# A change to a kernel

A Trainium2 kernel in raw Bass. Each change is traced through the code before it is run; then its result is given, and at the end why.

## The inputs

From the reference program:

~~~python
kernel_name = 'mk_prb_d1_jaxref_r8_4991f8'
~~~

The reference program's inputs, by name, type and shape:

~~~text
L0_attn_x: float32 [4, 512, 128]
L0_attn_A_log: float32 [64]
L0_attn_WB: float32 [64, 128]
L0_attn_bB: float32 [64]
L0_attn_WC: float32 [64, 128]
L0_attn_bC: float32 [64]
L0_attn_Wd: float32 [1, 128]
L0_attn_bd: float32 [1]
L0_attn_Wo: float32 [128, 64]
L0_attn_bo: float32 [128]
L0_ffn_input_ids: int32 [2, 64]
L0_ffn_gate_w: float32 [16, 128]
L0_ffn_gate_b: float32 [16]
L0_ffn_w13: float32 [16, 128, 128]
L0_ffn_w2: float32 [16, 128, 64]
L0_ffn_w13_s: float32 [128, 128]
L0_ffn_w2_s: float32 [128, 64]
~~~

## The kernel

This version passes the check below. Parts that the changes do not touch are left out, as marked.

~~~python
from contextlib import ExitStack
import numpy as np
import concourse.bass as bass
from concourse import mybir
F32 = mybir.dt.float32
F32R = mybir.dt.float32r
BF16 = mybir.dt.bfloat16
ALU = mybir.AluOpType
ACT = mybir.ActivationFunctionType
AX_X = mybir.AxisListType.X
P = 128
BATCH, SEQ, D = 4, 512, 128
STATES = 64
EXPERTS, INTER, TOPK = 16, 64, 4
ROUTE_SCALE = 2.5
ATTN_EPS, LN_EPS = 1e-6, 1e-5
TILE = SEQ
TILES = BATCH
SUB = TILE // P
BLOCKS = TILES * SUB
PAIRS = EXPERTS // 2
STEPS = PAIRS + 1
GROUPS = BATCH // 2
ROUTE = EXPERTS + 2
PARTS = 3
ROW = EXPERTS + 1
KSEL = PARTS * ROW
TAKEN = -3.0e38
FILLER = -2.0e38
WIDE = EXPERTS + 8 - TOPK
C_ROUTE = 0
C_UP = C_ROUTE + ROUTE
C_SHARED = C_UP + PAIRS * 256
C_B = C_SHARED + 256
C_DOWN = C_B + 256
C_TAIL = C_DOWN + PAIRS * 128
C_END = C_TAIL + 256
LOADS = [(0, C_UP + 256), (C_UP + 256, C_UP + 4 * 256), (C_UP + 4 * 256, C_DOWN), (C_DOWN, C_END)]
PIECES = [(0, C_UP + 256)] + [(C_UP + 256 * e, C_UP + 256 * (e + 1)) for e in range(1, PAIRS)] + [
    (C_SHARED, C_DOWN), (C_DOWN, C_DOWN + 512), (C_DOWN + 512, C_TAIL), (C_TAIL, C_END)]
V_ALOG, V_BB, V_BO, V_BD, V_GB = 0, 1, 2, 3, 4
V_END = V_GB + EXPERTS
SELECTORS = PAIRS + 2
SILU_BUFS = 3
V_BUFS = 18
H_BUFS = 3
SPLIT_BUFS = 4
TAILS = [((1, 6), 0), ((2, 3), 1), ((3, 1), 2), ((3, 5), 3)]
LEAD = 2
def piece_of(column):
    return next(n for n, (a, b) in enumerate(PIECES) if a <= column < b)
def load_of(piece):
    return next(n for n, (a, b) in enumerate(LOADS) if a <= PIECES[piece][0] < b)
DOWNS = [(b, e) for b in range(TILES) for e in range(PAIRS)]
for after, b in TAILS:
    DOWNS.insert(DOWNS.index(after) + 1, (b, PAIRS))
LAST_OF = [max(p for p, (tile, _) in enumerate(DOWNS) if tile == b) for b in range(TILES)]
FIRST_OF = [min(p for p, (tile, _) in enumerate(DOWNS) if tile == b) for b in range(TILES)]
START = """
stats0 split0 norm0 stats1 turn0 split1 norm1 up0 split2 stats2 turn1 up1 norm2 split3 up2 stats3 turn2 split4 up3
norm3 split5 up4 turn3 logits0 logits1 up5 split6 logits2 split7 up6 logits3 up7 consts0 split8 route0 up8 route1
up9 route2 split9 up10 route3 up11 route4 split10 up12 route5 up13 route6 split11 up14 route7 up15 soft0 route8 up16 soft1 route9
up17 soft2 route10 spread0"""
ATTENTION = ["delta0 delta1 decay0 bproj0 bproj1 attn0", "attn1 attn2", "attn3 attn4", "attn5 attn6", "attn7", "attn8",
             "attn10 attn11", "attn12 attn13", "attn14 attn15", "attn16", "attn17", "attn18"]
def make_plan():
    plan = [(x.rstrip("0123456789"), int(x[len(x.rstrip("0123456789")):])) for x in START.split()]
    attention = [x.split() for x in ATTENTION]
    down, cast = 0, 0
    total = TILES * STEPS
    first_up = 1 + max(n for what, n in plan if what == "up")
    for j in range(first_up, total + 1):
        if j < total:
            plan.append(("up", j))
        if attention:
            plan += [(x.rstrip("0123456789"), int(x[len(x.rstrip("0123456789")):])) for x in attention.pop(0)]
        upto = (j - first_up + 1) * total // (total - first_up) if j < total else total
        while down < upto:
            while cast < min(total, down + 1 + LEAD) and (DOWNS[cast][0] * STEPS + DOWNS[cast][1] < j or j == total):
                plan.append(("cast", cast))
                cast += 1
            if down == cast:
                break
            plan.append(("down", down))
            if down in LAST_OF:
                plan.append(("out", LAST_OF.index(down)))
            down += 1
    assert not attention
    assert down == total
    for b in range(TILES):
        assert plan.index(("attn", 10 * (b // 2) + 8)) < plan.index(("cast", DOWNS.index((b, PAIRS))))
    ahead = 0
    for what, n in plan:
        ahead += what == "up" and n % STEPS < PAIRS
        ahead -= what == "cast" and DOWNS[n][1] < PAIRS
        assert ahead <= V_BUFS
    return plan
def build(nc, x_rows, x_cols, weights, vectors, sel, ident, out):
    plan = make_plan()
    with ExitStack() as ctx:
        def sb(name, shape, dt=F32):
            return ctx.enter_context(nc.sbuf_tensor(name, shape, dt))
        def sem(name):
            return ctx.enter_context(nc.semaphore(name))
        xr = sb("xr", [P, BLOCKS, D])
        xt = sb("xt", [P, BATCH * SEQ])
        w = sb("w", [P, C_END])
        wh = sb("wh", [P, C_END], F32R)
        wl = sb("wl", [P, C_END], F32R)
        vec = sb("vec", [P, V_END])
        sels = sb("sels", [KSEL, SELECTORS, P], BF16)
        idf = sb("idf", [P, P])
# ... lines 113 to 120 left out
        xh = sb("xh", [P, BATCH * SEQ], F32R)
        xl = sb("xl", [P, BATCH * SEQ], F32R)
# ... lines 123 to 132 left out
        a_neg = sb("a_neg", [P, 1])
        a_eps = sb("a_eps", [P, 1])
        a_rec = sb("a_rec", [P, 1])
        bb_rec = sb("bb_rec", [P, 1])
        lexp = sb("lexp", [P, BLOCKS, EXPERTS])
        lexp1 = sb("lexp1", [P, BLOCKS, EXPERTS])
        scores = sb("scores", [P, BLOCKS, EXPERTS])
        biased = sb("biased", [P, BLOCKS, WIDE])
        top8 = sb("top8", [P, BLOCKS, 8])
# ... lines 142 to 156 left out
        tail = sb("tail", [P, TILES, TILE])
        sels_in = tail[0:KSEL, 0:3, :].rearrange("k t n -> k (t n)")[:, 0:SELECTORS * P].rearrange(
            "k (s n) -> k s n", s=SELECTORS)
        ones = sb("ones", [P, TILE])
        zeros = sb("zeros", [P, TILE])
        da = sb("da", [P, GROUPS, TILE])
        ct = sb("ct", [P, GROUPS, TILE + 1])
        ct_eps = sb("ct_eps", [P, GROUPS, TILE])
        ct_rec = sb("ct_rec", [P, GROUPS, TILE])
        bs = sb("bs", [P, GROUPS, TILE])
        db = sb("db", [P, GROUPS, TILE])
        z, s, state = ct_eps, da, bs
        y = sb("y", [P, 2, TILE])
        def bank(name):
            return ctx.enter_context(nc.psum_tensor(name, [P, TILE], F32))
        gate_ps = [bank("gate0"), bank("gate1")]
        up_ps = [bank("up0"), bank("up1")]
        cast_ps = bank("cast")
        y_ps = [bank("y0"), bank("y1")]
        misc_ps = bank("misc")
        turn_ps = [y_ps[0], y_ps[1], cast_ps, y_ps[0]]
        logits = misc_ps[:, 0:BLOCKS * ROUTE].rearrange("p (q r) -> p q r", r=ROUTE)
        spread_ps = [y_ps[1], misc_ps]
        pair_ps = [y_ps[1], misc_ps]
        consts_done = sem("consts_done")
        x_in = [sem(f"x_in{b}") for b in range(TILES)]
        w_in = [sem(f"w_in{n}") for n in range(len(LOADS))]
        const_in = sem("const_in")
        xt_in = sem("xt_in")
# ... lines 186 to 193 left out
        xl_done = sem("xl_done")
        wh_done = sem("wh_done")
        wl_done = sem("wl_done")
        logits_done = sem("logits_done")
        zb_done = sem("zb_done")
        exp_done = sem("exp_done")
# ... lines 200 to 202 left out
        routed_done = sem("routed_done")
        a_done = sem("a_done")
        spread_done = sem("spread_done")
        routed_t_done = sem("routed_t_done")
        delta_done = sem("delta_done")
        da_done = sem("da_done")
        b_done = sem("b_done")
        bs_done = sem("bs_done")
        ct_done = sem("ct_done")
        ct_eps_done = sem("ct_eps_done")
        db_done = sem("db_done")
        rec_done = sem("rec_done")
# ... lines 215 to 217 left out
        attn_done = sem("attn_done")
# ... lines 219 to 224 left out
        hl_done = sem("hl_done")
        down_done = sem("down_done")
        y_done = sem("y_done")
        y_out = [sem("y_out0"), sem("y_out1")]
        block = ctx.enter_context(nc.Block())
        def position(i):
            return DOWNS.index(divmod(i, PAIRS))
        def cols(b):
            return slice(b * TILE, (b + 1) * TILE)
        def shared_half(b):
            return slice(64, 128) if b % 2 == 0 else slice(0, 64)
        def attn_half(b):
            return slice(0, 64) if b % 2 == 0 else slice(64, 128)
        @block.sync
        def _(sp):
            sp.dma_start(xr[:, 0:SUB, :], x_rows[:, 0:SUB, :]).then_inc(x_in[0], 16)
            for b in range(1, TILES):
                sp.dma_start(xr[:, b * SUB:(b + 1) * SUB, :],
                             x_rows[:, b * SUB:(b + 1) * SUB, :]).then_inc(x_in[b], 16)
                if b == 1:
                    sp.dma_start(vec[:], vectors).then_inc(const_in, 16)
                    sp.dma_start(sels_in, sel).then_inc(const_in, 16)
            sp.dma_start(xt[:], x_cols).then_inc(xt_in, 16)
            for b in range(TILES):
                sp.wait_ge(y_done, b + 1)
                sp.dma_start(out[:, cols(b)], y[:, b % 2, :]).then_inc(y_out[b % 2], 16)
            for n in range(2):
                sp.wait_ge(y_out[n], 16 * TILES // 2)
        @block.gpsimd
        def _(pool):
            steps = [0]
            def link(ins):
                steps[0] += 1
                ins.then_inc(pool_step, 1)
                pool.wait_ge(pool_step, steps[0])
            pool.memset(minus_half[:], -0.5).then_inc(filled, 1)
            pool.memset(ones[:], 1.0).then_inc(filled, 1)
            pool.memset(zeros[:], 0.0).then_inc(filled, 1)
            pool.memset(ct[:, :, 0:1], 1.0).then_inc(filled, 1)
            pool.memset(biased[:, :, EXPERTS:WIDE], FILLER).then_inc(filled, 1)
            pool.wait_ge(filled, 5)
            for what, n in plan:
                if what == "stats":
                    q = slice(n * SUB, (n + 1) * SUB)
                    pool.wait_ge(var_done, n + 1)
                    pool.tensor_tensor(rstd[:, q], var_eps[:, q], minus_half[:], ALU.pow).then_inc(rstd_done, 1)
                if what == "split":
                    a, b = PIECES[n]
                    pool.wait_ge(wh_done, n + 1)
                    pool.tensor_tensor(wl[:, a:b], w[:, a:b], wh[:, a:b].bitcast(F32),
                                       ALU.subtract).then_inc(wl_done, 1)
                if what == "attn" and n % 10 == 1:
                    g = n // 10
                    pool.wait_ge(ct_done, g + 1)
                    pool.tensor_scalar(ct_eps[:, g, :], ct[:, g, 0:TILE], ATTN_EPS, 1.0, ALU.add,
                                       ALU.mult).then_inc(ct_eps_done, 1)
                if what == "attn" and n % 10 == 6:
                    g = n // 10
                    pool.wait_ge(rec_done, 4 * (g + 1))
                    pool.wait_ge(db_done, g + 1)
                    pool.tensor_tensor(z[:, g, :], db[:, g, :], ct_rec[:, g, :], ALU.mult).then_inc(z_done, 1)
                if what == "attn" and n % 10 == 7:
                    g = n // 10
                    pool.wait_ge(s_done, g + 1)
                    pool.tensor_tensor(state[:, g, :], ct[:, g, 0:TILE], s[:, g, :],
                                       ALU.mult).then_inc(state_done, 1)
                if what == "cast":
                    b, e = DOWNS[n]
                    pool.wait_ge(hh_done, n + 1)
                    if n >= SPLIT_BUFS:
                        pool.wait_ge(down_done, n - SPLIT_BUFS + 1)
                    src = h[:, (b * PAIRS + e) % H_BUFS, :] if e < PAIRS else tail[:, b, :]
                    pool.tensor_tensor(hl[:, n % SPLIT_BUFS, :], src, hh[:, n % SPLIT_BUFS, :].bitcast(F32),
                                       ALU.subtract).then_inc(hl_done, 1)
        @block.scalar
        def _(act):
            steps = [0]
            def link(ins):
                steps[0] += 1
                ins.then_inc(act_step, 1)
                act.wait_ge(act_step, steps[0])
            for n, (a, b) in enumerate(LOADS):
                act.dma_start(w[:, a:b], weights[:, a:b]).then_inc(w_in[n], 16)
                if n == 0:
                    act.dma_start(idf[:], ident).then_inc(const_in, 16)
            act.preload_act_table_set("silu_and_others")
            for what, n in plan:
                if what == "norm" and n > 0:
                    act.wait_ge(shift_done, n)
                    for q in range(n * SUB, (n + 1) * SUB):
                        last = act.activation(xr[:, q, :], xr[:, q, :], ACT.Identity, bias=shift[:, q:q + 1],
                                              scale=rstd[:, q:q + 1])
                    last.then_inc(norm_act, 1)
                if what == "split":
                    a, b = PIECES[n]
                    act.wait_ge(w_in[load_of(n)], 16)
                    act.activation(wh[:, a:b], w[:, a:b], ACT.Copy).then_inc(wh_done, 1)
                if what == "consts":
                    act.wait_ge(const_in, 48)
                    act.activation(sels[:], sels_in, ACT.Copy).then_inc(consts_done, 1)
                    act.activation(idb[:], idf[:], ACT.Copy).then_inc(consts_done, 1)
                if what == "turn":
                    act.wait_ge(turned, n + 1)
                    act.activation(xh[:, cols(n)], turn_ps[n][:], ACT.Copy).then_inc(xh_done, 1)
                if what == "route" and n == 0:
                    act.preload_act_table_set("natural_log_exp_and_others")
                    act.wait_ge(zb_done, 1)
                    act.activation(lexp[:], logits[:, :, 0:EXPERTS], ACT.Exp, scale=-1.0).then_inc(exp_done, 1)
                    link(act.activation(zabs[:], zb[:], ACT.Abs))
                    link(act.activation(zexp[:], zabs[:], ACT.Exp, scale=-1.0))
                    act.activation(zln[:], zexp[:], ACT.Ln, bias=1.0).then_inc(exp_done, 1)
                    act.preload_act_table_set("silu_and_others")
                if what == "spread":
                    for m in range(2):
                        act.wait_ge(spread_done, m + 1)
                        act.activation(routed_t[:, 2 * m * TILE:(2 * m + 2) * TILE],
                                       spread_ps[m][:].bitcast(BF16)[0:KSEL, :], ACT.Copy).then_inc(routed_t_done, 1)
                if what == "decay":
                    act.preload_act_table_set("natural_log_exp_and_others")
                    act.wait_ge(a_done, 1)
                    for g in range(GROUPS):
                        act.wait_ge(delta_done, g + 1)
                        act.activation(da[:, g, :], pair_ps[g][:], ACT.Exp, scale=a_neg[:, 0:1]).then_inc(da_done, 1)
                    act.preload_act_table_set("silu_and_others")
                if what == "bproj":
                    act.wait_ge(b_done, n + 1)
                    act.activation(bs[:, n, :], pair_ps[n][:], ACT.Identity, bias=bb_rec[:, 0:1],
                                   scale=a_rec[:, 0:1]).then_inc(bs_done, 1)
                if what == "up":
                    b, e = divmod(n, STEPS)
                    act.wait_ge(up_done, n + 1)
                    if n >= SILU_BUFS:
                        act.wait_ge(v_done, n - SILU_BUFS + 1)
                    if e < PAIRS:
                        act.activation(silu[:, n % SILU_BUFS, :], gate_ps[n % 2][:], ACT.Silu).then_inc(silu_done, 1)
                    else:
                        act.activation(silu[shared_half(b), n % SILU_BUFS, :], gate_ps[n % 2][attn_half(b), :],
                                       ACT.Silu).then_inc(silu_done, 1)
                if what == "cast":
# ... lines 364 to 366 left out
                    else:
                        act.wait_ge(v_done, b * STEPS + STEPS)
                        act.wait_ge(attn_done, b + 1)
                    if n >= SPLIT_BUFS:
                        act.wait_ge(down_done, n - SPLIT_BUFS + 1)
                    src = h[:, (b * PAIRS + e) % H_BUFS, :] if e < PAIRS else tail[:, b, :]
                    act.activation(hh[:, n % SPLIT_BUFS, :], src, ACT.Copy).then_inc(hh_done, 1)
        @block.vector
        def _(dve):
            steps = [0]
            def link(ins):
                steps[0] += 1
                ins.then_inc(dve_step, 1)
                dve.wait_ge(dve_step, steps[0])
            for what, n in plan:
                if what == "stats":
                    dve.wait_ge(x_in[n], 16)
                    qs = range(n * SUB, (n + 1) * SUB)
                    for q in qs:
# ... lines 386 to 394 left out
                if what == "norm" and n == 0:
                    dve.wait_ge(rstd_done, 1)
                    dve.wait_ge(var_done, 1)
                    for q in range(SUB):
                        last = dve.tensor_scalar(xr[:, q, :], xr[:, q, :], neg_mean[:, q:q + 1],
                                                 rstd[:, q:q + 1], ALU.add, ALU.mult)
                    last.then_inc(norm_done, 1)
                if what == "norm" and n > 0:
                    q = slice(n * SUB, (n + 1) * SUB)
                    dve.wait_ge(rstd_done, n + 1)
                    dve.tensor_tensor(shift[:, q], neg_mean[:, q], rstd[:, q], ALU.mult).then_inc(shift_done, 1)
                if what == "turn":
                    dve.wait_ge(xh_done, n + 1)
                    dve.tensor_tensor(xl[:, cols(n)], turn_ps[n][:], xh[:, cols(n)].bitcast(F32),
                                      ALU.subtract).then_inc(xl_done, 1)
                if what == "route" and n == 0:
                    dve.wait_ge(const_in, 48)
                    dve.wait_ge(logits_done, TILES)
                    dve.wait_ge(filled, 5)
                    dve.tensor_copy(zb[:, BLOCKS:BLOCKS + 1], vec[:, V_ALOG:V_ALOG + 1])
                    dve.tensor_scalar(zb[:, 0:BLOCKS], logits[:, :, EXPERTS], vec[:, V_BD:V_BD + 1], None,
                                      ALU.add).then_inc(zb_done, 1)
                if what == "route" and n == 1:
                    dve.wait_ge(exp_done, 1)
                    link(dve.tensor_scalar(lexp1[:], lexp[:], 1.0, None, ALU.add))
                if what == "route" and n in (1, 2):
# ... lines 421 to 445 left out
                if what == "soft" and n == 0:
                    dve.wait_ge(exp_done, 2)
                    link(dve.tensor_scalar(zexp1[:], zexp[:], 1.0, None, ALU.add))
                    link(dve.scalar_tensor_tensor(out=zlost[:], in0=zexp1[:], scalar=1.0, in1=zexp[:],
# ... lines 450 to 452 left out
                if what == "soft" and n == 1:
                    link(dve.tensor_tensor(zlog1p[:], zln[:], zfix[:], ALU.subtract))
                    link(dve.scalar_tensor_tensor(out=softplus[:], in0=zb[:], scalar=0.0, in1=zlog1p[:], op0=ALU.max,
                                                  op1=ALU.add))
                    link(dve.tensor_copy(routed[:, :, EXPERTS], softplus[:, 0:BLOCKS]))
                if what == "soft" and n == 2:
                    link(dve.tensor_scalar(a_neg[:], softplus[:, BLOCKS:BLOCKS + 1], -1.0, None, ALU.mult))
                    link(dve.tensor_scalar(a_eps[:], a_neg[:], ATTN_EPS, None, ALU.add))
                    link(dve.reciprocal(a_rec[:], a_eps[:]))
                    dve.tensor_tensor(bb_rec[:], vec[:, V_BB:V_BB + 1], a_rec[:], ALU.mult).then_inc(a_done, 1)
                if what == "route" and n == 9:
                    link(dve.tensor_copy(routed16[:, :, 0, :], routed[:]))
                    link(dve.tensor_tensor(rest1[:], routed[:], routed16[:, :, 0, :], ALU.subtract))
                    link(dve.tensor_copy(routed16[:, :, 1, :], rest1[:]))
                if what == "route" and n == 10:
                    link(dve.tensor_tensor(rest2[:], rest1[:], routed16[:, :, 1, :], ALU.subtract))
                    dve.tensor_copy(routed16[:, :, 2, :], rest2[:]).then_inc(routed_done, 1)
                if what == "attn":
                    g, part = divmod(n, 10)
                    if part == 0:
                        dve.wait_ge(da_done, g + 1)
                        dve.tensor_tensor_scan(ct[:, g, 1:TILE + 1], da[:, g, :], zeros[:], 1.0, ALU.mult,
                                               ALU.add).then_inc(ct_done, 1)
                    if part == 1:
                        dve.wait_ge(bs_done, g + 1)
                        dve.scalar_tensor_tensor(out=db[:, g, :], in0=da[:, g, :], scalar=1.0, in1=bs[:, g, :],
                                                 op0=ALU.subtract, op1=ALU.mult).then_inc(db_done, 1)
                    if 2 <= part < 6:
                        c = slice((part - 2) * P, (part - 1) * P)
                        dve.wait_ge(ct_eps_done, g + 1)
                        dve.reciprocal(ct_rec[:, g, c], ct_eps[:, g, c]).then_inc(rec_done, 1)
                    if part == 7:
                        dve.wait_ge(z_done, g + 1)
                        dve.tensor_tensor_scan(s[:, g, :], ones[:], z[:, g, :], 0.0, ALU.mult,
                                               ALU.add).then_inc(s_done, 1)
                    if part == 8:
                        dve.wait_ge(state_done, g + 1)
                        for b in (2 * g, 2 * g + 1):
                            half = attn_half(b)
                            dve.wait_ge(consts_done, 1)
                            dve.tensor_tensor(tail[half, b, :], ct[half, g, 0:TILE], state[half, g, :],
                                              ALU.mult).then_inc(attn_done, 1)
                if what == "up":
                    b, e = divmod(n, STEPS)
                    dve.wait_ge(silu_done, n + 1)
                    if e < PAIRS:
                        dve.tensor_tensor(v[:, (b * PAIRS + e) % V_BUFS, :], silu[:, n % SILU_BUFS, :],
                                          up_ps[n % 2][:], ALU.mult).then_inc(v_done, 1)
                    else:
                        half = shared_half(b)
                        dve.wait_ge(consts_done, 1)
                        dve.tensor_tensor(tail[half, b, :], silu[half, n % SILU_BUFS, :], gate_ps[n % 2][half, :],
                                          ALU.mult).then_inc(v_done, 1)
                if what == "cast" and DOWNS[n][1] < PAIRS:
                    b, e = DOWNS[n]
# ... lines 508 to 512 left out
                    dve.tensor_tensor(h[:, i % H_BUFS, :], v[:, i % V_BUFS, :], cast_ps[:],
                                      ALU.mult).then_inc(h_done, 1)
                if what == "out":
                    dve.wait_ge(down_done, LAST_OF[n] + 1)
                    dve.wait_ge(xt_in, 16)
                    if n >= 2:
                        dve.wait_ge(y_out[n % 2], 16 * (n // 2))
                    dve.scalar_tensor_tensor(out=y[:, n % 2, :], in0=y_ps[n % 2][:], scalar=vec[:, V_BO:V_BO + 1],
                                             in1=xt[:, cols(n)], op0=ALU.add, op1=ALU.add).then_inc(y_done, 1)
        @block.tensor
        def _(pe):
            def product(dst, column, width, moving, first=True, last=True, lo_moving=None):
                h_, l_ = wh[:, column:column + width], wl[:, column:column + width]
                pe.matmul(dst, h_, moving, start=first, stop=False)
                pe.matmul(dst, l_, moving, start=False, stop=False)
                return pe.matmul(dst, h_, lo_moving, start=False, stop=last)
            for what, n in plan:
                if what == "turn":
                    if n == 0:
                        pe.wait_ge(const_in, 48)
                        pe.wait_ge(norm_done, 1)
                    else:
                        pe.wait_ge(norm_act, n)
                    if n == 3:
                        pe.wait_ge(xl_done, 1)
                    for q in range(SUB):
                        last = pe.transpose(turn_ps[n][:, q * P:(q + 1) * P], xr[:, n * SUB + q, :], idf[:])
                    last.then_inc(turned, 1)
                if what == "logits":
                    pe.wait_ge(xl_done, n + 1)
                    pe.wait_ge(wl_done, 1)
                    r = slice(C_ROUTE, C_ROUTE + ROUTE)
                    for q in range(n * SUB, (n + 1) * SUB):
                        t = slice(q * P, (q + 1) * P)
                        pe.matmul(logits[:, q, :], xh[:, t], wh[:, r], start=True, stop=False)
                        pe.matmul(logits[:, q, :], xl[:, t], wh[:, r], start=False, stop=False)
                        last = pe.matmul(logits[:, q, :], xh[:, t], wl[:, r], start=False, stop=True)
                    last.then_inc(logits_done, 1)
                if what == "spread":
                    pe.wait_ge(consts_done, 2)
                    pe.wait_ge(routed_done, 1)
                    pe.wait_ge(xl_done, 2)
                    for m in range(2):
                        for q in range(BLOCKS // 2):
                            last = pe.transpose(spread_ps[m][:].bitcast(BF16)[0:KSEL, q * P:(q + 1) * P],
                                                routed16[:, m * BLOCKS // 2 + q, :, :].rearrange("p a r -> p (a r)"),
                                                idb[:])
                        last.then_inc(spread_done, 1)
                if what == "delta":
                    pe.wait_ge(routed_t_done, 2)
                    pe.matmul(pair_ps[n][:], sels[:, PAIRS, :], routed_t[:, cols(2 * n)], start=True, stop=False)
                    pe.matmul(pair_ps[n][:], sels[:, PAIRS + 1, :], routed_t[:, cols(2 * n + 1)], start=False,
                              stop=True).then_inc(delta_done, 1)
                if what == "bproj":
                    pe.wait_ge(da_done, n + 1)
                    pe.wait_ge(wl_done, piece_of(C_B) + 1)
                    for m in range(2):
                        c = cols(2 * n + m)
                        last = product(pair_ps[n][:], C_B + m * P, P, xh[:, c], first=m == 0, last=m == 1,
                                       lo_moving=xl[:, c])
                    last.then_inc(b_done, 1)
                if what == "up":
                    b, e = divmod(n, STEPS)
                    c = cols(b)
                    pe.wait_ge(xl_done, b + 1)
                    if n >= 2:
                        pe.wait_ge(v_done, n - 1)
                    if e < PAIRS:
                        pe.wait_ge(wl_done, piece_of(C_UP + 256 * e) + 1)
                        product(gate_ps[n % 2][:], C_UP + 256 * e, P, xh[:, c], lo_moving=xl[:, c])
                        last = product(up_ps[n % 2][:], C_UP + 256 * e + P, P, xh[:, c], lo_moving=xl[:, c])
                    else:
                        pe.wait_ge(wl_done, piece_of(C_SHARED) + 1)
                        last = product(gate_ps[n % 2][:], C_SHARED + (b % 2) * P, P, xh[:, c], lo_moving=xl[:, c])
                    last.then_inc(up_done, 1)
                if what == "cast" and DOWNS[n][1] < PAIRS:
                    b, e = DOWNS[n]
                    i = b * PAIRS + e
                    pe.wait_ge(routed_t_done, 2)
                    pe.wait_ge(xl_done, 3)
                    if i:
                        pe.wait_ge(h_done, i)
                    pe.matmul(cast_ps[:], sels[:, e, :], routed_t[:, cols(b)], start=True,
                              stop=True).then_inc(cast_done, 1)
                if what == "down":
                    b, e = DOWNS[n]
                    pe.wait_ge(hl_done, n + 1)
                    if e == 0:
                        pe.wait_ge(wl_done, len(PIECES))
                        if b == 0:
                            pe.wait_ge(xl_done, 4)
                        if b == 1:
                            pe.wait_ge(bs_done, 1)
                        if b >= 2:
                            pe.wait_ge(y_done, b - 1)
                    column = C_DOWN + P * e if e < PAIRS else C_TAIL + P * (b % 2)
                    product(y_ps[b % 2][:], column, P, hh[:, n % SPLIT_BUFS, :], first=n == FIRST_OF[b], last=n == LAST_OF[b],
                            lo_moving=hl[:, n % SPLIT_BUFS, :]).then_inc(down_done, 1)
def layouts(a):
    zero = np.zeros((P, STATES), np.float32)
    x = a["L0_attn_x"].reshape(BATCH * SEQ, D)
    w13, w2 = a["L0_ffn_w13"], a["L0_ffn_w2"]
    gate_up = w13.reshape(PAIRS, 2, 2, INTER, D).transpose(4, 0, 2, 1, 3).reshape(D, PAIRS * 256)
    down = w2.reshape(PAIRS, 2, D, INTER).transpose(1, 3, 0, 2).reshape(P, PAIRS * D)
    gate_s, up_s = a["L0_ffn_w13_s"][:INTER].T, a["L0_ffn_w13_s"][INTER:].T
    wb, wo, w2_s, wd = a["L0_attn_WB"].T, a["L0_attn_Wo"].T, a["L0_ffn_w2_s"].T, a["L0_attn_Wd"].T
    weights = np.concatenate([
        a["L0_ffn_gate_w"].T, wd, wd, gate_up, gate_s, up_s, up_s, gate_s, wb, zero, zero, wb, down,
        np.concatenate([wo, w2_s]), np.concatenate([w2_s, wo])], axis=1)
    vectors = np.concatenate([
        np.tile(a["L0_attn_A_log"], 2)[:, None], np.tile(a["L0_attn_bB"], 2)[:, None], a["L0_attn_bo"][:, None],
        np.tile(a["L0_attn_bd"], P)[:, None], np.tile(a["L0_ffn_gate_b"][None, :], (P, 1))], axis=1)
    sel = np.zeros((KSEL, SELECTORS, P), np.float32)
    for part in range(PARTS):
        for e in range(EXPERTS):
            sel[part * ROW + e, e // 2, (e % 2) * INTER:(e % 2 + 1) * INTER] = 1
        sel[part * ROW + EXPERTS, PAIRS, 0:STATES] = 1
        sel[part * ROW + EXPERTS, PAIRS + 1, STATES:P] = 1
    return {
        "x_rows": x.reshape(BLOCKS, P, D).transpose(1, 0, 2),
        "x_cols": x.T,
        "weights": weights,
        "vectors": vectors,
        "sel": sel,
        "ident": np.eye(P, dtype=np.float32),
    }
def kernel(**inputs):
    import concourse.bacc as bacc
    from concourse.bass_utils import run_bass_kernel_spmd
    arrays = {k: np.ascontiguousarray(v) for k, v in layouts({k: np.asarray(v) for k, v in inputs.items()}).items()}
    nc = bacc.Bacc("TRN2", target_bir_lowering=False, num_devices=1)
    args = [nc.dram_tensor(k, v.shape, mybir.dt.from_np(v.dtype), kind="ExternalInput").ap()
            for k, v in arrays.items()]
    out = nc.dram_tensor("out", (D, BATCH * SEQ), F32, kind="ExternalOutput").ap()
    build(nc, *args, out)
    result = run_bass_kernel_spmd(nc, [arrays], core_ids=[0]).results[0]["out"]
    return np.ascontiguousarray(result.T).reshape(BATCH, SEQ, D)
~~~

## The check

Each version is built for the chip and then run in the instruction-level simulator with its race detector on. The run must end, and the outputs must be finite and agree with the reference within bounds. A version can fail by a data race, a semaphore race, a deadlock, NaN or inf, wrong values, a read of memory that it has not written, or a refusal by the build. The simulator fills memory that was never written with NaN and refuses most reads of bytes that still belong to an earlier tile.

## Change 1, to the kernel above

~~~diff
--- before.py
+++ after.py
@@ -21,23 +21,23 @@
 PAIRS = EXPERTS // 2
 STEPS = PAIRS + 1
 GROUPS = BATCH // 2
-ROUTE = EXPERTS + 2
+ROUTE = EXPERTS + 1
 PARTS = 3
 ROW = EXPERTS + 1
 KSEL = PARTS * ROW
 TAKEN = -3.0e38
 FILLER = -2.0e38
 WIDE = EXPERTS + 8 - TOPK
-C_ROUTE = 0
-C_UP = C_ROUTE + ROUTE
-C_SHARED = C_UP + PAIRS * 256
-C_B = C_SHARED + 256
-C_DOWN = C_B + 256
+C_PROJ = 3 * 256
+C_SHARED = (PAIRS + 1) * 256
+C_DOWN = C_SHARED + 256
 C_TAIL = C_DOWN + PAIRS * 128
 C_END = C_TAIL + 256
-LOADS = [(0, C_UP + 256), (C_UP + 256, C_UP + 4 * 256), (C_UP + 4 * 256, C_DOWN), (C_DOWN, C_END)]
-PIECES = [(0, C_UP + 256)] + [(C_UP + 256 * e, C_UP + 256 * (e + 1)) for e in range(1, PAIRS)] + [
-    (C_SHARED, C_DOWN), (C_DOWN, C_DOWN + 512), (C_DOWN + 512, C_TAIL), (C_TAIL, C_END)]
+LOADS = [(0, 512), (512, 1536), (1536, C_DOWN), (C_DOWN, C_END)]
+PIECES = [(c, c + 256) for c in range(0, C_DOWN, 256)] + [(C_DOWN, C_DOWN + 512), (C_DOWN + 512, C_TAIL),
+                                                          (C_TAIL, C_END)]
+def up_column(e):
+    return 256 * e if 256 * e < C_PROJ else 256 * (e + 1)
 V_ALOG, V_BB, V_BO, V_BD, V_GB = 0, 1, 2, 3, 4
 V_END = V_GB + EXPERTS
 SELECTORS = PAIRS + 2
@@ -57,11 +57,11 @@
 LAST_OF = [max(p for p, (tile, _) in enumerate(DOWNS) if tile == b) for b in range(TILES)]
 FIRST_OF = [min(p for p, (tile, _) in enumerate(DOWNS) if tile == b) for b in range(TILES)]
 START = """
-stats0 split0 norm0 stats1 turn0 split1 norm1 up0 split2 stats2 turn1 up1 norm2 split3 up2 stats3 turn2 split4 up3
-norm3 split5 up4 turn3 logits0 logits1 up5 split6 logits2 split7 up6 logits3 up7 consts0 split8 route0 up8 route1
-up9 route2 split9 up10 route3 up11 route4 split10 up12 route5 up13 route6 split11 up14 route7 up15 soft0 route8 up16 soft1 route9
-up17 soft2 route10 spread0"""
-ATTENTION = ["delta0 delta1 decay0 bproj0 bproj1 attn0", "attn1 attn2", "attn3 attn4", "attn5 attn6", "attn7", "attn8",
+stats0 split0 stats1 norm0 turn0 stats2 norm1 split1 stats3 up0 split2 norm2 turn1 up1 norm3 split3 turn2 up2
+proj0 turn3 split4 up3 proj1 split5 up4 proj2 split6 up5 proj3 split7 up6 logits0 consts0 up7 split8 up8 split9 route0
+up9 route1 up10 route2 split10 up11 route3 up12 route4 up13 route5 split11 up14 route6 up15 route7 split12
+up16 soft0 route8 up17 soft1 route9 up18 soft2 route10 spread0"""
+ATTENTION = ["delta0 delta1 decay0 attn0", "attn1 attn2", "attn3 attn4", "attn5 attn6", "attn7", "attn8",
              "attn10 attn11", "attn12 attn13", "attn14 attn15", "attn16", "attn17", "attn18"]
 def make_plan():
     plan = [(x.rstrip("0123456789"), int(x[len(x.rstrip("0123456789")):])) for x in START.split()]
@@ -133,7 +133,7 @@
         a_neg = sb("a_neg", [P, 1])
         a_eps = sb("a_eps", [P, 1])
         a_rec = sb("a_rec", [P, 1])
-        bb_rec = sb("bb_rec", [P, 1])
+        logits_t = sb("logits_t", [P, GROUPS, TILE])
         lexp = sb("lexp", [P, BLOCKS, EXPERTS])
         lexp1 = sb("lexp1", [P, BLOCKS, EXPERTS])
         scores = sb("scores", [P, BLOCKS, EXPERTS])
@@ -174,8 +174,9 @@
         cast_ps = bank("cast")
         y_ps = [bank("y0"), bank("y1")]
         misc_ps = bank("misc")
-        turn_ps = [y_ps[0], y_ps[1], cast_ps, y_ps[0]]
-        logits = misc_ps[:, 0:BLOCKS * ROUTE].rearrange("p (q r) -> p q r", r=ROUTE)
+        turn_ps = [y_ps[0], y_ps[1], y_ps[0], y_ps[1]]
+        proj_ps = [misc_ps, cast_ps, misc_ps, cast_ps]
+        logits = y_ps[0][:, 0:BLOCKS * ROUTE].rearrange("p (q r) -> p q r", r=ROUTE)
         spread_ps = [y_ps[1], misc_ps]
         pair_ps = [y_ps[1], misc_ps]
         consts_done = sem("consts_done")
@@ -206,8 +207,9 @@
         routed_t_done = sem("routed_t_done")
         delta_done = sem("delta_done")
         da_done = sem("da_done")
-        b_done = sem("b_done")
+        proj_done = sem("proj_done")
         bs_done = sem("bs_done")
+        logits_t_done = sem("logits_t_done")
         ct_done = sem("ct_done")
         ct_eps_done = sem("ct_eps_done")
         db_done = sem("db_done")
@@ -237,13 +239,22 @@
             return slice(0, 64) if b % 2 == 0 else slice(64, 128)
         @block.sync
         def _(sp):
-            sp.dma_start(xr[:, 0:SUB, :], x_rows[:, 0:SUB, :]).then_inc(x_in[0], 16)
-            for b in range(1, TILES):
-                sp.dma_start(xr[:, b * SUB:(b + 1) * SUB, :],
-                             x_rows[:, b * SUB:(b + 1) * SUB, :]).then_inc(x_in[b], 16)
-                if b == 1:
-                    sp.dma_start(vec[:], vectors).then_inc(const_in, 16)
-                    sp.dma_start(sels_in, sel).then_inc(const_in, 16)
+            def load_x(b):
+                sp.dma_start(xr[:, b * SUB:(b + 1) * SUB, :], x_rows[:, b * SUB:(b + 1) * SUB, :]).then_inc(x_in[b], 16)
+            def load_w(n):
+                a, b = LOADS[n]
+                sp.dma_start(w[:, a:b], weights[:, a:b]).then_inc(w_in[n], 16)
+            load_x(0)
+            load_w(0)
+            load_x(1)
+            sp.dma_start(idf[:], ident).then_inc(const_in, 16)
+            load_x(2)
+            load_w(1)
+            load_x(3)
+            load_w(2)
+            sp.dma_start(vec[:], vectors).then_inc(const_in, 16)
+            sp.dma_start(sels_in, sel).then_inc(const_in, 16)
+            load_w(3)
             sp.dma_start(xt[:], x_cols).then_inc(xt_in, 16)
             for b in range(TILES):
                 sp.wait_ge(y_done, b + 1)
@@ -303,10 +314,6 @@
                 steps[0] += 1
                 ins.then_inc(act_step, 1)
                 act.wait_ge(act_step, steps[0])
-            for n, (a, b) in enumerate(LOADS):
-                act.dma_start(w[:, a:b], weights[:, a:b]).then_inc(w_in[n], 16)
-                if n == 0:
-                    act.dma_start(idf[:], ident).then_inc(const_in, 16)
             act.preload_act_table_set("silu_and_others")
             for what, n in plan:
                 if what == "norm" and n > 0:
@@ -346,10 +353,15 @@
                         act.wait_ge(delta_done, g + 1)
                         act.activation(da[:, g, :], pair_ps[g][:], ACT.Exp, scale=a_neg[:, 0:1]).then_inc(da_done, 1)
                     act.preload_act_table_set("silu_and_others")
-                if what == "bproj":
-                    act.wait_ge(b_done, n + 1)
-                    act.activation(bs[:, n, :], pair_ps[n][:], ACT.Identity, bias=bb_rec[:, 0:1],
-                                   scale=a_rec[:, 0:1]).then_inc(bs_done, 1)
+                if what == "proj":
+                    act.wait_ge(proj_done, n + 1)
+                    half, other = attn_half(n), shared_half(n)
+                    act.activation(logits_t[other, n // 2, :], proj_ps[n][other, :], ACT.Copy).then_inc(
+                        logits_t_done, 1)
+                    if n == 0:
+                        act.wait_ge(const_in, 48)
+                    act.activation(bs[half, n // 2, :], proj_ps[n][half, :], ACT.Identity,
+                                   bias=vec[half, V_BB:V_BB + 1]).then_inc(bs_done, 1)
                 if what == "up":
                     b, e = divmod(n, STEPS)
                     act.wait_ge(up_done, n + 1)
@@ -409,7 +421,7 @@
                                       ALU.subtract).then_inc(xl_done, 1)
                 if what == "route" and n == 0:
                     dve.wait_ge(const_in, 48)
-                    dve.wait_ge(logits_done, TILES)
+                    dve.wait_ge(logits_done, 1)
                     dve.wait_ge(filled, 5)
                     dve.tensor_copy(zb[:, BLOCKS:BLOCKS + 1], vec[:, V_ALOG:V_ALOG + 1])
                     dve.tensor_scalar(zb[:, 0:BLOCKS], logits[:, :, EXPERTS], vec[:, V_BD:V_BD + 1], None,
@@ -458,8 +470,7 @@
                 if what == "soft" and n == 2:
                     link(dve.tensor_scalar(a_neg[:], softplus[:, BLOCKS:BLOCKS + 1], -1.0, None, ALU.mult))
                     link(dve.tensor_scalar(a_eps[:], a_neg[:], ATTN_EPS, None, ALU.add))
-                    link(dve.reciprocal(a_rec[:], a_eps[:]))
-                    dve.tensor_tensor(bb_rec[:], vec[:, V_BB:V_BB + 1], a_rec[:], ALU.mult).then_inc(a_done, 1)
+                    dve.reciprocal(a_rec[:], a_eps[:]).then_inc(a_done, 1)
                 if what == "route" and n == 9:
                     link(dve.tensor_copy(routed16[:, :, 0, :], routed[:]))
                     link(dve.tensor_tensor(rest1[:], routed[:], routed16[:, :, 0, :], ALU.subtract))
@@ -474,7 +485,7 @@
                         dve.tensor_tensor_scan(ct[:, g, 1:TILE + 1], da[:, g, :], zeros[:], 1.0, ALU.mult,
                                                ALU.add).then_inc(ct_done, 1)
                     if part == 1:
-                        dve.wait_ge(bs_done, g + 1)
+                        dve.wait_ge(bs_done, 2 * (g + 1))
                         dve.scalar_tensor_tensor(out=db[:, g, :], in0=da[:, g, :], scalar=1.0, in1=bs[:, g, :],
                                                  op0=ALU.subtract, op1=ALU.mult).then_inc(db_done, 1)
                     if 2 <= part < 6:
@@ -487,11 +498,13 @@
                                                ALU.add).then_inc(s_done, 1)
                     if part == 8:
                         dve.wait_ge(state_done, g + 1)
+                        dve.wait_ge(a_done, 1)
                         for b in (2 * g, 2 * g + 1):
                             half = attn_half(b)
                             dve.wait_ge(consts_done, 1)
-                            dve.tensor_tensor(tail[half, b, :], ct[half, g, 0:TILE], state[half, g, :],
-                                              ALU.mult).then_inc(attn_done, 1)
+                            dve.scalar_tensor_tensor(out=tail[half, b, :], in0=ct[half, g, 0:TILE],
+                                                     scalar=a_rec[half, 0:1], in1=state[half, g, :], op0=ALU.mult,
+                                                     op1=ALU.mult).then_inc(attn_done, 1)
                 if what == "up":
                     b, e = divmod(n, STEPS)
                     dve.wait_ge(silu_done, n + 1)
@@ -533,25 +546,32 @@
                         pe.wait_ge(norm_done, 1)
                     else:
                         pe.wait_ge(norm_act, n)
-                    if n == 3:
-                        pe.wait_ge(xl_done, 1)
+                    if n >= 2:
+                        pe.wait_ge(xl_done, n - 1)
                     for q in range(SUB):
                         last = pe.transpose(turn_ps[n][:, q * P:(q + 1) * P], xr[:, n * SUB + q, :], idf[:])
                     last.then_inc(turned, 1)
+                if what == "proj":
+                    pe.wait_ge(xl_done, n + 1)
+                    pe.wait_ge(wl_done, piece_of(C_PROJ) + 1)
+                    if n >= 2:
+                        pe.wait_ge(bs_done, n - 1)
+                    product(proj_ps[n][:], C_PROJ + P * (n % 2), P, xh[:, cols(n)],
+                            lo_moving=xl[:, cols(n)]).then_inc(proj_done, 1)
                 if what == "logits":
-                    pe.wait_ge(xl_done, n + 1)
-                    pe.wait_ge(wl_done, 1)
-                    r = slice(C_ROUTE, C_ROUTE + ROUTE)
-                    for q in range(n * SUB, (n + 1) * SUB):
-                        t = slice(q * P, (q + 1) * P)
-                        pe.matmul(logits[:, q, :], xh[:, t], wh[:, r], start=True, stop=False)
-                        pe.matmul(logits[:, q, :], xl[:, t], wh[:, r], start=False, stop=False)
-                        last = pe.matmul(logits[:, q, :], xh[:, t], wl[:, r], start=False, stop=True)
+                    pe.wait_ge(xl_done, 3)
+                    for b in range(TILES):
+                        pe.wait_ge(logits_t_done, b + 1)
+                        r = slice(shared_half(b).start, shared_half(b).start + ROUTE)
+                        for q in range(SUB):
+                            last = pe.transpose(logits[:, b * SUB + q, :], logits_t[r, b // 2, q * P:(q + 1) * P],
+                                                idf[r, r])
                     last.then_inc(logits_done, 1)
                 if what == "spread":
                     pe.wait_ge(consts_done, 2)
                     pe.wait_ge(routed_done, 1)
-                    pe.wait_ge(xl_done, 2)
+                    pe.wait_ge(xl_done, 4)
+                    pe.wait_ge(bs_done, 3)
                     for m in range(2):
                         for q in range(BLOCKS // 2):
                             last = pe.transpose(spread_ps[m][:].bitcast(BF16)[0:KSEL, q * P:(q + 1) * P],
@@ -563,14 +583,6 @@
                     pe.matmul(pair_ps[n][:], sels[:, PAIRS, :], routed_t[:, cols(2 * n)], start=True, stop=False)
                     pe.matmul(pair_ps[n][:], sels[:, PAIRS + 1, :], routed_t[:, cols(2 * n + 1)], start=False,
                               stop=True).then_inc(delta_done, 1)
-                if what == "bproj":
-                    pe.wait_ge(da_done, n + 1)
-                    pe.wait_ge(wl_done, piece_of(C_B) + 1)
-                    for m in range(2):
-                        c = cols(2 * n + m)
-                        last = product(pair_ps[n][:], C_B + m * P, P, xh[:, c], first=m == 0, last=m == 1,
-                                       lo_moving=xl[:, c])
-                    last.then_inc(b_done, 1)
                 if what == "up":
                     b, e = divmod(n, STEPS)
                     c = cols(b)
@@ -578,9 +590,9 @@
                     if n >= 2:
                         pe.wait_ge(v_done, n - 1)
                     if e < PAIRS:
-                        pe.wait_ge(wl_done, piece_of(C_UP + 256 * e) + 1)
-                        product(gate_ps[n % 2][:], C_UP + 256 * e, P, xh[:, c], lo_moving=xl[:, c])
-                        last = product(up_ps[n % 2][:], C_UP + 256 * e + P, P, xh[:, c], lo_moving=xl[:, c])
+                        pe.wait_ge(wl_done, piece_of(up_column(e)) + 1)
+                        product(gate_ps[n % 2][:], up_column(e), P, xh[:, c], lo_moving=xl[:, c])
+                        last = product(up_ps[n % 2][:], up_column(e) + P, P, xh[:, c], lo_moving=xl[:, c])
                     else:
                         pe.wait_ge(wl_done, piece_of(C_SHARED) + 1)
                         last = product(gate_ps[n % 2][:], C_SHARED + (b % 2) * P, P, xh[:, c], lo_moving=xl[:, c])
@@ -589,7 +601,7 @@
                     b, e = DOWNS[n]
                     i = b * PAIRS + e
                     pe.wait_ge(routed_t_done, 2)
-                    pe.wait_ge(xl_done, 3)
+                    pe.wait_ge(bs_done, 4)
                     if i:
                         pe.wait_ge(h_done, i)
                     pe.matmul(cast_ps[:], sels[:, e, :], routed_t[:, cols(b)], start=True,
@@ -600,24 +612,24 @@
                     if e == 0:
                         pe.wait_ge(wl_done, len(PIECES))
                         if b == 0:
-                            pe.wait_ge(xl_done, 4)
+                            pe.wait_ge(exp_done, 1)
                         if b == 1:
-                            pe.wait_ge(bs_done, 1)
+                            pe.wait_ge(da_done, 1)
                         if b >= 2:
                             pe.wait_ge(y_done, b - 1)
                     column = C_DOWN + P * e if e < PAIRS else C_TAIL + P * (b % 2)
                     product(y_ps[b % 2][:], column, P, hh[:, n % SPLIT_BUFS, :], first=n == FIRST_OF[b], last=n == LAST_OF[b],
                             lo_moving=hl[:, n % SPLIT_BUFS, :]).then_inc(down_done, 1)
 def layouts(a):
-    zero = np.zeros((P, STATES), np.float32)
     x = a["L0_attn_x"].reshape(BATCH * SEQ, D)
     w13, w2 = a["L0_ffn_w13"], a["L0_ffn_w2"]
     gate_up = w13.reshape(PAIRS, 2, 2, INTER, D).transpose(4, 0, 2, 1, 3).reshape(D, PAIRS * 256)
     down = w2.reshape(PAIRS, 2, D, INTER).transpose(1, 3, 0, 2).reshape(P, PAIRS * D)
     gate_s, up_s = a["L0_ffn_w13_s"][:INTER].T, a["L0_ffn_w13_s"][INTER:].T
     wb, wo, w2_s, wd = a["L0_attn_WB"].T, a["L0_attn_Wo"].T, a["L0_ffn_w2_s"].T, a["L0_attn_Wd"].T
+    route = np.concatenate([a["L0_ffn_gate_w"].T, wd, np.zeros((D, STATES - ROUTE), np.float32)], axis=1)
     weights = np.concatenate([
-        a["L0_ffn_gate_w"].T, wd, wd, gate_up, gate_s, up_s, up_s, gate_s, wb, zero, zero, wb, down,
+        gate_up[:, :C_PROJ], wb, route, route, wb, gate_up[:, C_PROJ:], gate_s, up_s, up_s, gate_s, down,
         np.concatenate([wo, w2_s]), np.concatenate([w2_s, wo])], axis=1)
     vectors = np.concatenate([
         np.tile(a["L0_attn_A_log"], 2)[:, None], np.tile(a["L0_attn_bB"], 2)[:, None], a["L0_attn_bo"][:, None],
~~~

### Trace

1. The diff in order.
 - Constants: `ROUTE` becomes 17; `C_UP`, `C_B`, `C_ROUTE` go; `C_PROJ=768`, `C_SHARED=2304`, `C_DOWN=2560`; new `LOADS`, `PIECES`, `up_column`.
 - `START` and `ATTENTION` are reordered; `proj` replaces `bproj`; `logits0` alone remains.
 - `bb_rec` is replaced by `logits_t`. Banks: `turn_ps` uses y0,y1,y0,y1; `proj_ps` uses misc,cast,misc,cast; logits move to y0.
 - Semaphores: `proj_done` and `logits_t_done` replace `b_done`.
 - All input DMAs move to SP.
 - ACT gains `proj` with two activations; DVE changes `route0`, `soft2`, `attn` parts 1 and 8.
 - PE changes waits in `turn`, `spread`, `cast`, `down`, adds `proj`, makes logits by transposes, and uses `up_column`.
 - `layouts` reorders the weights.

2. Layout sums. Weights hold 768 + (64+64+64+64) + 1280 + 256 + 1024 + 256 = 3648 columns; `C_END` = 2560+1024+256 = 3840. These disagree, so the terms are recounted in step 3.

3. `gate_up[:, C_PROJ:]` has 2048-768 = 1280 columns, and the shared group `gate_s, up_s, up_s, gate_s` has 256. Then 768+256+1280 = 2304, +256 = 2560, +1024 = 3584, +256 = 3840. Step 2 added wrongly; the widths match.

4. Does the plan survive its asserts? `first_up` is 1+18 = 19. Ups 0..19 include two shared ones (8 and 17), so `ahead` reaches 18 at up19, which equals `V_BUFS`. At j=19 `upto` is 36//17 = 2, and casts 0..3 bring it to 14. It trends down after that.
 `attn8` enters at j=24; (0,8) is DOWNS index 15, cast before down13, and `upto` is 12 at j=24, so that cast falls in j=25. `attn18` enters at j=30 with `upto` 25; (2,8) is index 28, cast before down26, at j=31. Twelve attention entries fit in j=19..36. The asserts hold.

5. Input DMAs. `const_in` receives 16 from ident, vec and sel, and every printed waiter asks for 48, the full total. Each `x_in` and `w_in` has one DMA. None of the SP loads waits on anything, so the loads themselves cannot block.

6. Bank reuse at the start. turn2 writes y0 after `xl_done >= 1`, which follows the DVE read of turn0; that DVE read itself waited on `xh_done`. turn3 writes y1 after `xl_done >= 2`. Logits write y0 after `xl_done >= 3`, which covers turn2's readers. proj2 rewrites misc after `bs_done >= 1`; the `logits_t` copy of proj0 stands before that activation on ACT, whose queue the Trainium skill's PSUM page describes as strict FIFO. proj3 rewrites the cast bank after `bs_done >= 2`. No conflict appears here.

7. New operands. `logits_t[r, ...]` with r = 64:81 or 0:17 and `idf[r, r]` start in the same partitions, and the output is fp32 [128,17] in y0. The columns run to 16*17 = 272 of 512. The rows of r lie inside the half that the ACT copy wrote: for b=0 `shared_half` is 64:128, and `route` stands in the weight columns 64:128 of the first projection block. Bias `vec[half, ...]` is read after `const_in` 48. ACT reads PSUM and writes SBUF, which is legal.

8. Early progress of the queues. PE runs turn0, up0, turn1, up1, turn2, up2, proj0, turn3, up3, proj1, up4, proj2, up5, proj3, up6, logits0, up7, up8. ACT runs split0, turn0, norm1, split1, up0, split2, norm2, turn1, up1, norm3, split3, turn2, up2, proj0, turn3, split4, up3. up0 needs `xl_done` 1 and `wl_done` 1, from turn0 and split0, both earlier on ACT. turn1 needs `norm_act` 1, turn2 needs 2, turn3 needs 3; norm1, norm2, norm3 all stand before the ACT entries that depend on those turns. All advance.

9. Does each up find its weight piece cast before ACT blocks on that up? PE quotes `pe.wait_ge(wl_done, piece_of(up_column(e)) + 1)`. Pieces 0..9 are 256 columns each.
 - e=0,1,2: columns 0,256,512; needed counts 1,2,3; split2 precedes up2 and even up1.
 - proj: column 768, piece 3, count 4; split3 precedes proj0.
 - e=3: `256*3 < 768` is false, column 1024, piece 4, count 5; the order is `split4 up3`.
 - e=4,5: counts 6 and 7; `split5 up4`, `split6 up5`.
 - e=6: column 1792, piece 7, count 8; `split7 up6`.
 - e=7: column 2048, piece 8, count 9. The plan reads `up6 logits0 consts0 up7 split8`.

10. Following e=7. ACT at up7 executes `act.wait_ge(up_done, n + 1)`, that is 8. `up_done` 8 comes only from PE's up7, which waits for `wl_done >= 9`. Each split adds one to `wl_done`, made by Pool after `pool.wait_ge(wh_done, n + 1)`; the ninth is split8 and needs `wh_done` 9. `wh_done` 9 comes from ACT's `act.activation(wh[:, a:b], ...)` in split8, which stands after up7 on the same ACT queue. Only splits 0..7 are issued before, giving 8.

11. Can another engine supply the ninth count? The printed code increments `wh_done` only in the ACT split and `wl_done` only in the Pool split. The loop ACT up7 → PE up7 → Pool split8 → ACT split8 is closed. Every engine stops: DVE's up7 waits for `silu_done` 8, SP for `y_done` 1.

12. The same shape recurs one step on: up8 is the shared step at 2304, piece 9, count 10, and split9 follows up8. The old code had piece 7 for e=7 and piece 8 for the shared step, with split7 and split8 ahead of them; inserting the projection piece at index 3 shifted the numbers by one.

13. Later places. `db` is guarded by `bs_done` 2(g+1). The division by `a_eps` moves linearly past the scan into `a_rec` in part 8, after `a_done`. `down` for b=0 starts after `exp_done` 1, and b=1 after `da_done` 1, covering the readers of y0 and y1. `spread` waits for `bs_done` 3, covering misc. None of this is reached.

14. Weighing. The cycle at up7 depends only on program order and counts, so it holds on every schedule; nothing before it in the printed lines races or is refused. The forecast is a hang with `wl_done` at 8.

Verdict before the run: it deadlocks (chance of passing: 2 in 100).

### Result

The version failed with a data race.

~~~text
PsumBankConflict: PSUM bank conflict (core 0): PE WRITE(y0) and the earlier PE WRITE(y0) both use PSUM bank 5, partitions 0-31, and nothing orders them: the earlier instruction is PE instruction #74 and engine PE is only synchronized with PE instructions through #64. PSUM collision: two Tensor Engine matmuls from different row tiles (stationary operands at SBUF partitions 64 and 0, tiling mode 32x128) write the same PSUM bank quadrant (partitions 0-127 and 0-127) without ordering. The PE array runs different row tiles of one tiling mode concurrently; on trn2 this is NRT error 1004 (PSUM_COLLISION) at 4 or more fp32 columns per matmul and silently wrong sums at 1-2 columns.
Prior Instruction I-1068 :  PE Matmult out=[dt.float32@y0_set+51:[[512, 128], [1, 17]]] in=[dt.float32@idf_set+8256:[[128, 17], [1, 17]], dt.float32@logits_t_set+65920:[[1024, 17], [1, 128]]] start_tensor_calc=True stop_tensor_calc=True is_transpose=True tile_size=(32, 128) tile_position=(64, 0) 
Current Instruction I-1070 :  PE Matmult wait:S[logits_t_done]>=2 out=[dt.float32@y0_set+68:[[512, 128], [1, 17]]] in=[dt.float32@idf_set:[[128, 17], [1, 17]], dt.float32@logits_t_set:[[1024, 17], [1, 128]]] start_tensor_calc=True stop_tensor_calc=True is_transpose=True tile_size=(32, 128) tile_position=(0, 0) 
~~~

## Trying a fix

Two TensorE writes to y0 (bank 5) collide: I-1068, `tile_position=(64, 0)`, and I-1070, `(0, 0)`. In the new `logits` branch `shared_half(b)` starts `logits_t[r, ...]` at 64 for b=0 and at 0 for b=1. With 17 rows these are different row tiles, which run concurrently. `logits_t_done` 2 orders the ACT copy, not the earlier transpose. The switch recurs at b=2 and b=3. A repair must supply completion of each batch before the next. Counting `logits_done` per batch keeps the design, and `route0` must then wait for `TILES`. Steps 9 to 12 hold as well: up7 needs `wl_done` 9 from split8, queued behind it on ACT, and up8 needs 10 from split9. Both splits must move ahead.

~~~diff
--- before.py
+++ after.py
@@ -59,5 +59,5 @@
 START = """
 stats0 split0 stats1 norm0 turn0 stats2 norm1 split1 stats3 up0 split2 norm2 turn1 up1 norm3 split3 turn2 up2
-proj0 turn3 split4 up3 proj1 split5 up4 proj2 split6 up5 proj3 split7 up6 logits0 consts0 up7 split8 up8 split9 route0
+proj0 turn3 split4 up3 proj1 split5 up4 proj2 split6 up5 proj3 split7 up6 logits0 consts0 split8 up7 split9 up8 route0
 up9 route1 up10 route2 split10 up11 route3 up12 route4 up13 route5 split11 up14 route6 up15 route7 split12
 up16 soft0 route8 up17 soft1 route9 up18 soft2 route10 spread0"""
@@ -422,5 +422,5 @@
                 if what == "route" and n == 0:
                     dve.wait_ge(const_in, 48)
-                    dve.wait_ge(logits_done, 1)
+                    dve.wait_ge(logits_done, TILES)
                     dve.wait_ge(filled, 5)
                     dve.tensor_copy(zb[:, BLOCKS:BLOCKS + 1], vec[:, V_ALOG:V_ALOG + 1])
@@ -567,5 +567,6 @@
                             last = pe.transpose(logits[:, b * SUB + q, :], logits_t[r, b // 2, q * P:(q + 1) * P],
                                                 idf[r, r])
-                    last.then_inc(logits_done, 1)
+                        last.then_inc(logits_done, 1)
+                        pe.wait_ge(logits_done, b + 1)
                 if what == "spread":
                     pe.wait_ge(consts_done, 2)
~~~

Each batch's last transpose completes before TensorE starts the other row tile, and four increments match the count that `route0` awaits. TensorE waits only on work already issued, so no cycle arises. With split8 and split9 moved, up7 and up8 find counts 9 and 10. Their load waits on nothing, and the plan's asserts do not count splits. The remaining risk is a later fault in left-out lines or in the reordered attention, which the first run never reached. Chance of passing: 85 in 100.

The patched version passed the check.

The run confirms that the patched version passes; it was not run on a chip. The per-batch waits cure the collision by completing one row tile before the next starts. The wait after b=3 guards no switch and is more order than needed; the order b=0, 2, 1, 3 would leave one switch. The try's sentence that a repair must supply completion of each batch before the next is therefore too strict: it is enough to order the writes between which the row tile changes, or to put the two row tiles in different banks. Moving split8 and split9 follows from the counts, but no run tested it alone.

## Why change 1 failed

The rule is in the message and in the Trainium skill's PSUM page: TensorE writes from different row tiles of one tiling mode into one bank × quadrant need synchronisation, and queue order does not supply it. Disjoint columns do not help.

Before the change, the `logits` matmuls contracted over all 128 partitions of `xh[:, t]` and `xl[:, t]`, so no switch of row tile could occur.

A chip can meet this fault: each output has 17 fp32 columns, and the page measured error 1004 from 4 columns up.

The trace in hindsight. Step 7 missed the switch of row tile. It wrote, truly, "`logits_t[r, ...]` with r = 64:81 or 0:17 and `idf[r, r]` start in the same partitions", checked the two operands of one transpose against each other, and never compared consecutive transposes. Step 6 checked y0 only against earlier readers, so its "No conflict appears here" is false for the logits. Both left out that writes of one engine into disjoint columns of a bank can need ordering. Step 14's claim that nothing earlier races is therefore false.

The cycle of steps 9 to 11 recounts correctly. No run shows that hang, because `logits0` precedes up7 on PE and the checker stopped there. The patched version orders `split8 up7 split9 up8`, so it has neither this cycle nor the one of step 12. Step 2's wrong sum was already corrected in step 3.

To carry over. When a change makes small-contraction matmuls or transposes start at different SBUF partitions, list the row tile and PSUM bank of the PE writes. Two row tiles of one tiling mode on one bank × quadrant need a wait or an explicit drain even where their columns are disjoint.
